# A change to a kernel

A Trainium2 kernel in Tile for eight cores. Each change is traced through the code before it is run; then its result is given, and at the end why.

## The inputs

From the reference program:

~~~python
kernel_name = 'mk_vit_tower_cls_d1_tok_img1024_r4_cda388'
~~~

The reference program's inputs, by name, type and shape, before any split over the cores:

~~~text
x: bfloat16 [32, 3, 96, 96]
cls_tok: bfloat16 [1, 1, 256]
L0_tok_W: bfloat16 [256, 768]
L0_tok_b: bfloat16 [256]
L0_attn_Wq: bfloat16 [256, 256]
L0_attn_Wk: bfloat16 [256, 256]
L0_attn_Wv: bfloat16 [256, 256]
L0_attn_Wo: bfloat16 [256, 256]
L0_attn_bo: bfloat16 [256]
L0_attn_betas: bfloat16 [1, 4, 1, 1]
L0_attn_mem: bfloat16 [4, 64, 64]
L0_attn_z: bfloat16 [4, 64, 1]
L0_ffn_shared_w1: bfloat16 [1024, 256]
L0_ffn_shared_w2: bfloat16 [256, 1024]
L0_ffn_experts_w1: bfloat16 [8, 1024, 256]
L0_ffn_experts_w2: bfloat16 [8, 256, 1024]
L0_ffn_gate_w: bfloat16 [8, 256]
~~~

## The kernel

This version passes the check below.

~~~python
from concourse import mybir
BF = mybir.dt.bfloat16
F32 = mybir.dt.float32
AF = mybir.ActivationFunctionType
ALU = mybir.AluOpType
AX = mybir.AxisListType
GROUPS = [list(range(8))]
def input_shard_spec():
    A = ("core_a", "core_b", "hbm")
    return {
        "x": (A, None, None, None),
        "L0_ffn_experts_w1": (A, None, None),
        "L0_ffn_experts_w2": (A, None, None),
        "L0_ffn_shared_w1": (A, None),
        "L0_ffn_shared_w2": (None, A),
    }
def kernel(tc, ins, outs):
    with tc.sbuf_pool(name="sb", bufs=1) as sb, tc.sbuf_pool(
        name="wk", bufs=2
    ) as wk, tc.sbuf_pool(name="fw", bufs=5) as fw, tc.psum_pool(
        name="pk", bufs=1
    ) as pk, tc.psum_pool(name="pw", bufs=6) as pw:
        body(tc, ins, outs, sb, wk, fw, pk, pw)
def body(tc, ins, outs, sb, wk, fw, pk, pw):
    nc = tc.nc
    T = 74
    NCH = 4
    NWARM = 9
    def work(shape, dt, name):
        return pw.tile(shape, dt, name=name, tag="w")
    locs = sb.tile([128, 512], BF, name="locs")
    loc = [sb.tile([128, 1024], BF, name=f"loc{c}") for c in range(NCH)]
    als = sb.tile([128, 8, 512], BF, name="als")
    al = [sb.tile([128, 8, 1024], BF, name=f"al{c}") for c in range(NCH)]
    og = [sb.tile([T, 8, 256], BF, name=f"og{p}") for p in range(2)]
    XK = [sb.tile([128, 2, 6, 96], BF, name=f"XK{p}") for p in range(2)]
    Wp = sb.tile([128, 2, 2, 1024], BF, name="Wp")
    w1 = sb.tile([128, 8, 256], BF, name="w1")
    w2 = sb.tile([128, 2, 1024], BF, name="w2")
    sw1 = sb.tile([128, 256], BF, name="sw1")
    sw2 = sb.tile([128, 2, 128], BF, name="sw2")
    wat = {n: sb.tile([128, 2, 256], BF, name="w_" + n) for n in ("Wq", "Wk", "Wv", "Wo")}
    bc2 = sb.tile([2, 256], BF, name="bc2")
    bo = sb.tile([1, 256], BF, name="bo")
    bet = sb.tile([T, 4], BF, name="bet")
    gwn = sb.tile([8, 256], BF, name="gwn")
    mzs = sb.tile([128, 2, 65], BF, name="mzs")
    MZ = sb.tile([128, 2, 130], F32, name="MZ")
    Ib = sb.tile([128, 128], BF, name="Ib")
    If = sb.tile([128, 128], F32, name="If")
    warm = sb.tile([128, 512], BF, name="warm")
    tiny = sb.tile([1, 2], F32, name="tiny")
    nc.vector.memset(warm[:].bitcast(F32), 0.0)
    nc.vector.memset(tiny[:], 0.0)
    nc.gpsimd.memset(Ib[:], 1.0)
    nc.gpsimd.affine_select(
        out=Ib[:], in_=Ib[:], pattern=[[-1, 128]], compare_op=ALU.is_equal,
        fill=0.0, base=0, channel_multiplier=1,
    )
    ind = sb.tile([2, 128], BF, name="ind")
    nc.gpsimd.memset(ind[:], 1.0)
    nc.gpsimd.affine_select(
        out=ind[:, 0:72], in_=ind[:, 0:72], pattern=[[0, 72]],
        compare_op=ALU.is_equal, fill=0.0, base=0, channel_multiplier=1,
    )
    nc.gpsimd.affine_select(
        out=ind[:, 72:128], in_=ind[:, 72:128], pattern=[[0, 56]],
        compare_op=ALU.is_equal, fill=0.0, base=-1, channel_multiplier=1,
    )
    xkf = [XK[p][32:64].rearrange("q i g w -> q (i g w)").bitcast(F32) for p in range(2)]
    nc.vector.memset(xkf[0], 0.0)
    nc.vector.memset(Wp[:, :, :, 760:1024], 0.0)
    nc.vector.memset(xkf[1], 0.0)
    nc.vector.memset(MZ[:], 0.0)
    wps_ = work([128, 512], F32, "warm_ps")
    for _ in range(NWARM):
        nc.tensor.matmul(wps_[:], warm[:, 0:128], warm[:], start=True, stop=True)
    x = ins["x"]
    def load_x(eng, b, c):
        eng.dma_start(
            out=XK[b // 2][16 * c : 16 * c + 16, b % 2],
            in_=x[b, c].rearrange("(gh i) w -> i gh w", i=16),
        )
    def load_a(eng, n):
        eng.dma_start(
            out=wat[n][:], in_=ins["L0_attn_" + n].rearrange("(m p) d -> p m d", p=128)
        )
    wps = ins["L0_tok_W"].rearrange("(m p) f -> p m f", p=128)
    nc.sync.dma_start(out=Wp[:, 0, 0, 0:768], in_=wps[:, 0])
    nc.scalar.dma_start(out=Wp[:, 1, 0, 0:768], in_=wps[:, 1])
    for c in range(3):
        load_x(nc.sync, 0, c)
        load_x(nc.scalar, 1, c)
    nc.gpsimd.dma_start(out=bc2[0:1], in_=ins["L0_tok_b"][None, :])
    nc.gpsimd.dma_start(out=bc2[1:2], in_=ins["cls_tok"][0])
    for c in range(3):
        load_x(nc.gpsimd, 2, c)
        load_x(nc.gpsimd, 3, c)
    nc.scalar.activation(tiny[:, 1:2], tiny[:, 0:1], AF.Exp)
    load_a(nc.sync, "Wq")
    load_a(nc.sync, "Wk")
    nc.sync.dma_start(out=sw1[:], in_=ins["L0_ffn_shared_w1"][:, :])
    nc.sync.dma_start(
        out=sw2[:], in_=ins["L0_ffn_shared_w2"].rearrange("(m p) h -> p m h", p=128)
    )
    w1v = ins["L0_ffn_experts_w1"][0].rearrange("(m p) d -> p m d", p=128)
    w2v = ins["L0_ffn_experts_w2"][0].rearrange("(k p) h -> p k h", p=128)
    nc.sync.dma_start(out=w1[:, 0:4], in_=w1v[:, 0:4])
    nc.sync.dma_start(out=w2[:, :, 0:512], in_=w2v[:, :, 0:512])
    load_a(nc.sync, "Wv")
    nc.sync.dma_start(out=w1[:, 4:8], in_=w1v[:, 4:8])
    nc.sync.dma_start(out=w2[:, :, 512:1024], in_=w2v[:, :, 512:1024])
    load_a(nc.sync, "Wo")
    nc.gpsimd.dma_start(
        out=mzs[:, :, 0:64], in_=ins["L0_attn_mem"].rearrange("(hp hh) d e -> (hh d) hp e", hh=2)
    )
    nc.gpsimd.dma_start(
        out=mzs[:, :, 64:65], in_=ins["L0_attn_z"].rearrange("(hp hh) d e -> (hh d) hp e", hh=2)
    )
    nc.gpsimd.dma_start(
        out=bet[:], in_=ins["L0_attn_betas"].rearrange("a h b c -> (a b c) h").to_broadcast([T, 4])
    )
    nc.gpsimd.dma_start(out=bo[:], in_=ins["L0_attn_bo"][None, :])
    nc.gpsimd.dma_start(out=gwn[:], in_=ins["L0_ffn_gate_w"][:, :])
    half = sb.tile([T, 1], F32, name="half")
    nc.vector.memset(half[:], -0.5)
    ones1 = sb.tile([1, T], BF, name="ones1")
    nc.vector.memset(ones1[:], 1.0)
    nc.scalar.copy(If[:], Ib[:])
    NEG = -1.0e30
    mk = sb.tile([T, T], BF, name="mk")
    nc.gpsimd.memset(mk[:], 0.0)
    def sel(lo, hi, step, op, base, cm, fill=NEG):
        nc.gpsimd.affine_select(
            out=mk[:, lo:hi], in_=mk[:, lo:hi], pattern=[[step, hi - lo]],
            compare_op=op, fill=fill, base=base, channel_multiplier=cm,
        )
    sel(0, 72, -1, ALU.is_ge, 0, 1)
    sel(0, 36, 0, ALU.is_ge, 35, -1)
    sel(0, 72, 0, ALU.is_ge, 71, -1)
    sel(72, 73, 0, ALU.is_ge, 35, -1)
    sel(72, 73, 0, ALU.not_equal, -72, 1, 0.0)
    sel(73, 74, 0, ALU.is_ge, -36, 1)
    sel(73, 74, 0, ALU.not_equal, -72, 1)
    iot_i = sb.tile([T, 8], mybir.dt.int32, name="iot_i")
    nc.gpsimd.iota(iot_i[:], pattern=[[1, 8]], base=0, channel_multiplier=0)
    iot = sb.tile([T, 8], F32, name="iot")
    nc.gpsimd.tensor_copy(iot[:], iot_i[:])
    g = sb.tile([T, 4], F32, name="g")
    g1 = sb.tile([T, 4], F32, name="g1")
    def prep_gates():
        eb = sb.tile([T, 4], F32, name="eb")
        nc.scalar.activation(eb[:], bet[:], AF.Exp, scale=-1.0)
        nc.vector.tensor_scalar(eb[:], eb[:], 1.0, None, ALU.add)
        nc.vector.reciprocal(g[:], eb[:])
        nc.vector.tensor_scalar(g1[:], g[:], -1.0, 1.0, ALU.mult, ALU.add)
        for hh in range(2):
            nc.vector.tensor_copy(
                MZ[64 * hh : 64 * hh + 64, :, 65 * hh : 65 * hh + 65],
                mzs[64 * hh : 64 * hh + 64],
            )
    gwT = sb.tile([128, 2, 8], F32, name="gwT")
    def prep_gw():
        gps = work([128, 2, 8], BF, "gw_ps")
        for k in range(2):
            nc.tensor.transpose(gps[:, k, :], gwn[:, k * 128 : k * 128 + 128], Ib[0:8, 0:8])
        nc.scalar.copy(gwT[:], gps[:])
    WpT = sb.tile([128, 8, 256], BF, name="WpT")
    def shift_w():
        nc.vector.tensor_copy(Wp[:, 0, 1, 0:760], Wp[:, 0, 0, 8:768])
        nc.scalar.copy(Wp[:, 1, 1, 0:760], Wp[:, 1, 0, 8:768])
    def shift_x(p):
        for i in range(2):
            nc.vector.tensor_copy(XK[p][64:112, i, :, 0:88], XK[p][0:48, i, :, 8:96])
    def prep_wp():
        for q in range(4):
            ps = work([128, 2, 256], BF, "wp_ps")
            for m in range(2):
                for j2 in range(2):
                    nc.tensor.transpose(
                        ps[:, j2, m * 128 : m * 128 + 128],
                        Wp[:, m].rearrange("p b f -> p (b f)")[:, q * 2 + j2 :: 16],
                        Ib[:],
                    )
            (nc.scalar.copy if q % 2 else nc.vector.tensor_copy)(WpT[:, 2 * q : 2 * q + 2], ps[:])
    WT = {}
    def prep_attn(n, eng):
        WT[n] = sb.tile([128, 2, 256], F32 if n in ("Wq", "Wk") else BF, name="T_" + n)
        ps = work([128, 2, 256], BF, "wa_ps")
        for k in range(2):
            for m in range(2):
                nc.tensor.transpose(
                    ps[:, k, m * 128 : m * 128 + 128], wat[n][:, m, k * 128 : k * 128 + 128], Ib[:]
                )
        eng(WT[n][:], ps[:])
    def prep_shared(eng):
        ps = work([128, 512], BF, "ws_ps")
        for k in range(2):
            nc.tensor.transpose(ps[:, k * 128 : k * 128 + 128], sw1[:, k * 128 : k * 128 + 128], Ib[:])
            nc.tensor.transpose(ps[:, 256 + k * 128 : 256 + k * 128 + 128], sw2[:, k, :], Ib[:])
        eng(locs[:], ps[:])
    def prep_chunk(c, half):
        if half == 0:
            prep_chunk.ps = work([128, 1024], BF, "wc_ps")
        ps = prep_chunk.ps
        for mm in range(2):
            m = 2 * c + mm
            for k in range(2):
                if half == 0:
                    nc.tensor.transpose(
                        ps[:, k * 256 + mm * 128 : k * 256 + mm * 128 + 128],
                        w1[:, m, k * 128 : k * 128 + 128], Ib[:],
                    )
                else:
                    nc.tensor.transpose(
                        ps[:, 512 + mm * 256 + k * 128 : 512 + mm * 256 + k * 128 + 128],
                        w2[:, k, m * 128 : m * 128 + 128], Ib[:],
                    )
        nc.scalar.copy(loc[c][:, 512 * half : 512 * half + 512], ps[:, 512 * half : 512 * half + 512])
    x2T = [sb.tile([128, 2, T], BF, name=f"x2T{p}") for p in range(2)]
    G = [sb.tile([128, 8, T], BF, name=f"G{p}") for p in range(2)]
    hps = [pk.tile([128, 404], F32, name=f"hp{p}") for p in range(2)]
    hp = [h[0:T, 0:256] for h in hps]
    yp = [h[:, 256:404].rearrange("p (k t) -> p k t", k=2) for h in hps]
    def attention(p):
        scs = []
        nc.tensor.matmul(
            hps[p][:, 0:256], ind[:], bc2[:], start=True, stop=False, skip_group_check=True
        )
        xv = XK[p][0:112].rearrange("q i g w -> q (i g w)")
        for jj in range(8):
            nc.tensor.matmul(
                hps[p][0:72, 0:256], xv[:, jj::16], WpT[0:112, jj, :],
                start=False, stop=(jj == 7), skip_group_check=True,
            )
        yield
        st = wk.tile([T, 6], F32, name="st")
        mv = wk.tile([T, 2], F32, name="mv")
        ve = wk.tile([T, 1], F32, name="ve")
        rs = wk.tile([T, 1], F32, name="rs")
        nc.vector.bn_stats(st[:], hp[p])
        yield
        nc.vector.bn_aggr(mv[:], st[:])
        nc.vector.tensor_scalar(ve[:], mv[:, 1:2], 1e-5, None, ALU.add)
        nc.gpsimd.tensor_tensor(rs[:], ve[:], half[:], ALU.pow)
        yield
        X = wk.tile([T, 256], F32, name="X")
        nc.vector.tensor_scalar(X[:], hp[p], mv[:, 0:1], rs[:], ALU.subtract, ALU.mult)
        yield
        xt = work([128, 2, T], F32, "xt_ps")
        for k in range(2):
            nc.tensor.transpose(xt[:, k, :], X[:, k * 128 : k * 128 + 128], If[0:T, 0:T])
        XTf = wk.tile([128, 2, T], F32, name="XTf")
        XTb = wk.tile([128, 2, T], BF, name="XTb")
        nc.vector.tensor_copy(XTf[:, 0], xt[:, 0])
        nc.scalar.copy(XTf[:, 1], xt[:, 1])
        nc.gpsimd.tensor_copy(XTb[:], XTf[:])
        yield
        qk = work([128, 4, T], F32, "qk_ps")
        for k in range(2):
            for a, n in enumerate(("Wq", "Wk")):
                for m in range(2):
                    nc.tensor.matmul(
                        qk[:, 2 * a + m, :], WT[n][:, k, m * 128 : m * 128 + 128], XTf[:, k, :],
                        start=(k == 0 and a == 0 and m == 0), stop=(k == 1), skip_group_check=True,
                    )
        for hh in range(2):
            sc = work([T, 2, T], F32, f"sc{hh}_ps")
            scs.append(sc)
            nc.tensor.matmul(
                sc[:], Ib[0:T, 0:T], mk[:].unsqueeze(1).to_broadcast([T, 2, T]),
                start=True, stop=False, skip_group_check=True,
            )
        yield
        qks = wk.tile([128, 4, T], F32, name="qks")
        nc.vector.tensor_copy(qks[:, 0:2], qk[:, 0:2])
        nc.scalar.copy(qks[:, 2:4], qk[:, 2:4])
        mn = wk.tile([128, 2, T], F32, name="mn")
        nc.gpsimd.tensor_scalar(mn[:], qks[:, 0:2, :], 0.0, None, ALU.min)
        mx = wk.tile([128, 2, T], F32, name="mx")
        nc.gpsimd.tensor_scalar(mx[:], qks[:, 0:2, :], 0.0, -1.0, ALU.max, ALU.add)
        yield
        for a in range(2):
            for hh in range(2):
                nc.tensor.matmul(
                    scs[hh][:, a, :], qks[64 * hh : 64 * hh + 64, a, :],
                    qks[64 * hh : 64 * hh + 64, 2 + a, :],
                    start=False, stop=(a == 1), skip_group_check=True,
                )
        vp = work([T, 4, 64], F32, "v_ps")
        for k in range(2):
            nc.tensor.matmul(vp[:], XTb[:, k, :], WT["Wv"][:, k, :], start=(k == 0), stop=(k == 1))
        th = wk.tile([128, 2, T], F32, name="th")
        nc.scalar.activation(th[:], mn[:], AF.Tanh, scale=0.5)
        e0 = wk.tile([128, 2, T], F32, name="e0")
        nc.scalar.activation(e0[:], mn[:], AF.Exp)
        nc.gpsimd.tensor_scalar(e0[:], e0[:], 1.0, 1.0, ALU.mult, ALU.add)
        yield
        nm = wk.tile([T, 4], F32, name="nm")
        sm = wk.tile([T, 4], F32, name="sm")
        P = wk.tile([T, 4, T], F32, name="P")
        for hh in range(2):
            nc.vector.tensor_reduce(
                nm[:, 2 * hh : 2 * hh + 2], scs[hh][:], AX.X, ALU.max, negate=True
            )
            for a in range(2):
                j = 2 * hh + a
                nc.scalar.activation(
                    P[:, j, :], scs[hh][:, a, :], AF.Exp,
                    bias=nm[:, j : j + 1], accum_out=sm[:, j : j + 1],
                )
        yield
        V = wk.tile([T, 4, 64], BF, name="V")
        nc.scalar.copy(V[:], vp[:])
        nt = wk.tile([128, 2, T], F32, name="nt")
        nc.vector.scalar_tensor_tensor(nt[:], th[:], 1.0, e0[:], ALU.subtract, ALU.mult)
        nc.vector.scalar_tensor_tensor(nt[:], nt[:], 4.0, e0[:], ALU.add, ALU.mult)
        sq = wk.tile([128, 2, T], F32, name="sq")
        nc.vector.scalar_tensor_tensor(sq[:], nt[:], 0.5, mx[:], ALU.mult, ALU.add)
        nd = work([T, 4, 65], F32, "nd_ps")
        for a in range(2):
            nc.tensor.matmul(
                nd[:, 2 * a : 2 * a + 2, :], sq[:, a, :], MZ[:, a, :], start=True, stop=True
            )
        yield
        rsm = wk.tile([T, 4], F32, name="rsm")
        nc.vector.reciprocal(rsm[:], sm[:])
        nc.vector.tensor_tensor(
            rsm[:].rearrange("p (hh hp) -> p hh hp", hh=2), rsm[:].rearrange("p (hh hp) -> p hh hp", hh=2),
            g1[:].rearrange("p (hp hh) -> p hh hp", hh=2), ALU.mult,
        )
        Pn = wk.tile([T, 4, T], BF, name="Pn")
        nc.vector.tensor_tensor(
            Pn[:], P[:], rsm[:].unsqueeze(2).to_broadcast([T, 4, T]), ALU.mult
        )
        yield
        pt = work([T, 4, T], BF, "pt_ps")
        for j in range(4):
            nc.tensor.transpose(pt[:, j, :], Pn[:, j, :], Ib[0:T, 0:T])
        PT = wk.tile([T, 4, T], BF, name="PT")
        nc.vector.tensor_copy(PT[:, 0:2], pt[:, 0:2])
        nc.scalar.copy(PT[:, 2:4], pt[:, 2:4])
        yield
        dn = wk.tile([T, 4], F32, name="dn")
        nc.vector.tensor_scalar(dn[:].unsqueeze(2), nd[:, :, 64:65], 1e-6, None, ALU.add)
        nc.vector.reciprocal(dn[:], dn[:])
        nc.vector.tensor_tensor(dn[:], dn[:], g[:], ALU.mult)
        A = wk.tile([T, 4, 64], BF, name="A")
        nc.vector.tensor_tensor(
            A[:], nd[:, :, 0:64], dn[:].unsqueeze(2).to_broadcast([T, 4, 64]), ALU.mult
        )
        at = work([128, 2, T], F32, "at_ps")
        for a in range(2):
            for hh in range(2):
                nc.tensor.matmul(
                    at[64 * hh : 64 * hh + 64, a, :], V[:, 2 * a + hh, :], PT[:, 2 * hh + a, :],
                    start=(a == 0), stop=False, skip_group_check=True,
                )
        yield
        for a in range(2):
            nc.tensor.matmul(
                at[:, a, :], A[:, 2 * a : 2 * a + 2, :], Ib[0:T, 0:T],
                start=False, stop=(a == 1), skip_group_check=True,
            )
        nc.tensor.matmul(hp[p], ones1[:], bo[:], start=False, stop=False, skip_group_check=True)
        oT = wk.tile([128, 2, T], BF, name="oT")
        nc.vector.tensor_copy(oT[:, 0], at[:, 0])
        nc.scalar.copy(oT[:, 1], at[:, 1])
        yield
        for k in range(2):
            nc.tensor.matmul(
                hp[p], oT[:, k, :], WT["Wo"][:, k, :], start=False, stop=(k == 1),
                skip_group_check=True,
            )
        st = wk.tile([T, 6], F32, name="st")
        mv = wk.tile([T, 2], F32, name="mv")
        ve = wk.tile([T, 1], F32, name="ve")
        rs = wk.tile([T, 1], F32, name="rs")
        nb = wk.tile([T, 1], F32, name="nb")
        nc.vector.bn_stats(st[:], hp[p])
        yield
        nc.vector.bn_aggr(mv[:], st[:])
        nc.vector.tensor_scalar(ve[:], mv[:, 1:2], 1e-5, None, ALU.add)
        nc.gpsimd.tensor_tensor(rs[:], ve[:], half[:], ALU.pow)
        yield
        X2b = wk.tile([T, 256], BF, name="X2b")
        X2 = wk.tile([T, 256], F32, name="X2")
        nc.vector.tensor_scalar(nb[:], mv[:, 0:1], rs[:], -1.0, ALU.mult, ALU.mult)
        nc.vector.tensor_scalar(X2b[:], hp[p], mv[:, 0:1], rs[:], ALU.subtract, ALU.mult)
        nc.scalar.activation(X2[:], hp[p], AF.Identity, bias=nb[:], scale=rs[:])
        x2p = work([128, 2, T], BF, "x2_ps")
        for k in range(2):
            nc.tensor.transpose(x2p[:, k, :], X2b[:, k * 128 : k * 128 + 128], Ib[0:T, 0:T])
        nc.vector.tensor_copy(x2T[p][:], x2p[:])
        yield
        x2q = work([128, 2, T], F32, "x2q_ps")
        for k in range(2):
            nc.tensor.transpose(x2q[:, k, :], X2[:, k * 128 : k * 128 + 128], If[0:T, 0:T])
        x2f = wk.tile([128, 2, T], F32, name="x2f")
        nc.vector.tensor_copy(x2f[:], x2q[:])
        yield
        lg = work([T, 8], F32, "lg_ps")
        for k in range(2):
            nc.tensor.matmul(lg[:], x2f[:, k, :], gwT[:, k, :], start=(k == 0), stop=(k == 1))
        lgs = wk.tile([T, 8], F32, name="lgs")
        nc.vector.tensor_copy(lgs[:], lg[:])
        m8 = wk.tile([T, 8], F32, name="m8")
        i8 = wk.tile([T, 8], mybir.dt.uint32, name="i8")
        pr = wk.tile([T, 4], F32, name="pr")
        i8f = wk.tile([T, 2], F32, name="i8f")
        nc.vector.max(m8[:], lgs[:])
        nc.vector.tensor_tensor(pr[:, 2:3], m8[:, 0:1], m8[:, 1:2], ALU.subtract)
        nc.scalar.activation(pr[:, 3:4], pr[:, 2:3], AF.Tanh, scale=0.5)
        nc.vector.max_index(i8[:], m8[:], lgs[:])
        nc.vector.tensor_copy(i8f[:], i8[:, 0:2])
        yield
        nc.vector.tensor_scalar(pr[:, 0:1], pr[:, 3:4], 0.5, 0.5, ALU.mult, ALU.add)
        nc.vector.tensor_scalar(pr[:, 1:2], pr[:, 3:4], -0.5, 0.5, ALU.mult, ALU.add)
        wa = wk.tile([T, 8], F32, name="wa")
        wb = wk.tile([T, 8], F32, name="wb")
        wg = wk.tile([T, 8], BF, name="wg")
        nc.vector.tensor_scalar(wa[:], iot[:], i8f[:, 0:1], pr[:, 0:1], ALU.is_equal, ALU.mult)
        nc.vector.tensor_scalar(wb[:], iot[:], i8f[:, 1:2], pr[:, 1:2], ALU.is_equal, ALU.mult)
        nc.vector.tensor_tensor(wg[:], wa[:], wb[:], ALU.add)
        yield
        for e4 in range(2):
            gp = work([128, 4, T], F32, "g_ps")
            for e in range(4):
                nc.tensor.matmul(
                    gp[:, e, :], wg[:, e4 * 4 + e : e4 * 4 + e + 1].to_broadcast([T, 128]),
                    Ib[0:T, 0:T], start=True, stop=True,
                )
            nc.scalar.copy(G[p][:, e4 * 4 : e4 * 4 + 4], gp[:])
        yield
    def unit(p, kind, i):
        tl = []
        if kind < 0:
            for r in range(4 * i, 4 * i + 4):
                tl.append(
                    (
                        [als[:, r, k * 128 : k * 128 + 128] for k in range(2)],
                        [als[:, r, 256 + k * 128 : 256 + k * 128 + 128] for k in range(2)],
                    )
                )
        else:
            a = al[kind]
            for e in (2 * i, 2 * i + 1):
                for s in range(2):
                    tl.append(
                        (
                            [a[:, e, k * 256 + s * 128 : k * 256 + s * 128 + 128] for k in range(2)],
                            [
                                a[:, e, 512 + s * 256 + k * 128 : 512 + s * 256 + k * 128 + 128]
                                for k in range(2)
                            ],
                        )
                    )
        return [p, kind, i, tl, None]
    def stage1(un):
        p, kind, i, tl, _ = un
        ps = work([128, 4, T], F32, "f_ps")
        for s in range(4):
            for k in range(2):
                nc.tensor.matmul(ps[:, s, :], tl[s][0][k], x2T[p][:, k, :], start=(k == 0), stop=(k == 1))
        h = fw.tile([128, 4, T], BF, name="hid")
        nc.scalar.activation(h[:], ps[:], AF.Silu)
        if kind >= 0:
            hg = fw.tile([128, 4, T], BF, name="hidg")
            nc.vector.tensor_tensor(
                hg[:].rearrange("p (e s) t -> p e s t", e=2),
                h[:].rearrange("p (e s) t -> p e s t", e=2),
                G[p][:, 2 * i : 2 * i + 2].unsqueeze(2).to_broadcast([128, 2, 2, T]),
                ALU.mult,
            )
            h = hg
        un[4] = h
    def stage2(un, last):
        p, kind, i, tl, h = un
        for s in range(4):
            for k in range(2):
                nc.tensor.matmul(
                    yp[p][:, k, :], tl[s][1][k], h[:, s, :],
                    start=False, stop=(last and s == 3 and k == 1), skip_group_check=True,
                )
    ob = [sb.tile([T, 256], BF, name=f"ob{p}") for p in range(2)]
    ov = outs[0].rearrange("(r p i) t d -> p i t r d", p=2, i=2)
    def finish(p, cc):
        yT = wk.tile([128, 2, T], BF, name="yT")
        nc.vector.tensor_copy(yT[:], yp[p])
        for k in range(2):
            nc.tensor.matmul(
                hps[p][0:T, k * 128 : k * 128 + 128], yT[:, k, :], Ib[:],
                start=False, stop=(k == 1), skip_group_check=True,
            )
        nc.vector.tensor_copy(ob[p][:], hp[p])
        inc = cc.remote_dma_broadcast_einops(
            og[p][:], ob[p][:], remote_sem=cc.sems[1 + NCH + p], repeat="R p f -> S p R f"
        )
        cc.wait_inc(cc.sems[1 + NCH + p], inc, acquire=[og[p][:]])
        nc.sync.dma_start(out=ov[p, 0, 1:37], in_=og[p][0:36])
        nc.scalar.dma_start(out=ov[p, 1, 1:37], in_=og[p][36:72])
        nc.sync.dma_start(out=ov[p, :, 0], in_=og[p][72:74])
    with tc.collective(
        replica_groups=GROUPS,
        shared_outs=[als[:]] + [a[:] for a in al] + [o[:] for o in og],
        sems=1 + NCH + 2,
    ) as cc:
        def send(i):
            dst, src = (als, locs) if i == 0 else (al[i - 1], loc[i - 1])
            inc = cc.remote_dma_broadcast_einops(
                dst[:], src[:], remote_sem=cc.sems[i], repeat="R p f -> S p R f"
            )
            cc.wait_inc(cc.sems[i], inc, acquire=[dst[:]])
        A = [attention(0), attention(1)]
        shift_x(0)
        shift_w()
        prep_wp()
        fill = [
            lambda: prep_attn("Wq", nc.vector.tensor_copy),
            lambda: prep_attn("Wk", nc.scalar.copy),
            lambda: shift_x(1),
            lambda: (prep_shared(nc.scalar.copy), send(0)),
            lambda: prep_chunk(0, 0),
            lambda: (prep_chunk(0, 1), send(1)),
            prep_gates,
            lambda: prep_attn("Wv", nc.scalar.copy),
            lambda: prep_chunk(1, 0),
            lambda: (prep_chunk(1, 1), send(2)),
            lambda: prep_attn("Wo", nc.scalar.copy),
            prep_gw,
            lambda: prep_chunk(2, 0),
            lambda: (prep_chunk(2, 1), send(3)),
            lambda: prep_chunk(3, 0),
            lambda: (prep_chunk(3, 1), send(4)),
        ]
        per_step = [2, 1, 2, 1, 0, 1, 1, 1, 0, 1, 0, 1, 1, 1, 1, 1, 1]
        LAG = 1
        def adv(p):
            next(A[p], None)
        fi = 0
        for step in range(24):
            adv(0)
            for _ in range(per_step[step] if step < len(per_step) else 0):
                if fi < len(fill):
                    fill[fi]()
                    fi += 1
            if step >= LAG:
                adv(1)
        order = [(-1, 0), (-1, 1)]
        units = []
        for c in range(-1, NCH):
            for p in range(2):
                for i in range(2 if c < 0 else 4):
                    units.append(unit(p, c, i))
        LA = 3
        lastof = {0: None, 1: None}
        for n, un in enumerate(units):
            lastof[un[0]] = n
        for n in range(len(units) + LA):
            if n < len(units):
                stage1(units[n])
            if n >= LA:
                m = n - LA
                stage2(units[m], lastof[units[m][0]] == m)
                if lastof[units[m][0]] == m:
                    finish(units[m][0], cc)
~~~

## The check

Each version is built for the chip and then run in the instruction-level simulator with its race detector on. The run must end, and the outputs must be finite and agree with the reference within bounds. A version can fail by a data race, a semaphore race, a deadlock, NaN or inf, wrong values, a read of memory that it has not written, or a refusal by the build. The simulator fills memory that was never written with NaN and refuses most reads of bytes that still belong to an earlier tile. Tile gives a tile its slot at its first write; tiles of one tag take their slots in the order in which the code first writes them, while other ready work may be reordered; a deadlock over slots is found when the kernel is built.

## Change 1, to the kernel above

~~~diff
--- before.py
+++ after.py
@@ -5,6 +5,11 @@
 ALU = mybir.AluOpType
 AX = mybir.AxisListType
 GROUPS = [list(range(8))]
+PLAN = (
+    "0ff" "f0" "f0" "1f" "0f" "01" "0" "1ff" "0" "1" "0f" "f1" "0" "1" "0" "10" "1f" "0"
+    "10" "1f0" "0f" "0f1" "0f1" "0f1" "0u1" "0u1" "u01" "u01" "u1" "u1" "u1" "u1" "u1"
+    "uuuuuuuuuuuuuuuuuuuuuuuuuuuuuuu"
+)
 def input_shard_spec():
     A = ("core_a", "core_b", "hbm")
     return {
@@ -48,6 +53,7 @@
     MZ = sb.tile([128, 2, 130], F32, name="MZ")
     Ib = sb.tile([128, 128], BF, name="Ib")
     If = sb.tile([128, 128], F32, name="If")
+    hps = [pk.tile([128, 404], F32, name=f"hp{p}") for p in range(2)]
     warm = sb.tile([128, 512], BF, name="warm")
     tiny = sb.tile([1, 2], F32, name="tiny")
     nc.vector.memset(warm[:].bitcast(F32), 0.0)
@@ -57,16 +63,6 @@
         out=Ib[:], in_=Ib[:], pattern=[[-1, 128]], compare_op=ALU.is_equal,
         fill=0.0, base=0, channel_multiplier=1,
     )
-    ind = sb.tile([2, 128], BF, name="ind")
-    nc.gpsimd.memset(ind[:], 1.0)
-    nc.gpsimd.affine_select(
-        out=ind[:, 0:72], in_=ind[:, 0:72], pattern=[[0, 72]],
-        compare_op=ALU.is_equal, fill=0.0, base=0, channel_multiplier=1,
-    )
-    nc.gpsimd.affine_select(
-        out=ind[:, 72:128], in_=ind[:, 72:128], pattern=[[0, 56]],
-        compare_op=ALU.is_equal, fill=0.0, base=-1, channel_multiplier=1,
-    )
     xkf = [XK[p][32:64].rearrange("q i g w -> q (i g w)").bitcast(F32) for p in range(2)]
     nc.vector.memset(xkf[0], 0.0)
     nc.vector.memset(Wp[:, :, :, 760:1024], 0.0)
@@ -75,6 +71,10 @@
     wps_ = work([128, 512], F32, "warm_ps")
     for _ in range(NWARM):
         nc.tensor.matmul(wps_[:], warm[:, 0:128], warm[:], start=True, stop=True)
+    for p in range(2):
+        nc.tensor.matmul(
+            hps[p][:], warm[:, 0:128], warm[:, 0:404], start=True, stop=False, skip_group_check=True
+        )
     x = ins["x"]
     def load_x(eng, b, c):
         eng.dma_start(
@@ -86,47 +86,57 @@
             out=wat[n][:], in_=ins["L0_attn_" + n].rearrange("(m p) d -> p m d", p=128)
         )
     wps = ins["L0_tok_W"].rearrange("(m p) f -> p m f", p=128)
+    w1v = ins["L0_ffn_experts_w1"][0].rearrange("(m p) d -> p m d", p=128)
+    w2v = ins["L0_ffn_experts_w2"][0].rearrange("(k p) h -> p k h", p=128)
     nc.sync.dma_start(out=Wp[:, 0, 0, 0:768], in_=wps[:, 0])
     nc.scalar.dma_start(out=Wp[:, 1, 0, 0:768], in_=wps[:, 1])
     for c in range(3):
         load_x(nc.sync, 0, c)
         load_x(nc.scalar, 1, c)
-    nc.gpsimd.dma_start(out=bc2[0:1], in_=ins["L0_tok_b"][None, :])
-    nc.gpsimd.dma_start(out=bc2[1:2], in_=ins["cls_tok"][0])
     for c in range(3):
         load_x(nc.gpsimd, 2, c)
         load_x(nc.gpsimd, 3, c)
     nc.scalar.activation(tiny[:, 1:2], tiny[:, 0:1], AF.Exp)
     load_a(nc.sync, "Wq")
     load_a(nc.sync, "Wk")
+    nc.gpsimd.dma_start(out=bc2[0:1], in_=ins["L0_tok_b"][None, :])
+    nc.gpsimd.dma_start(out=bc2[1:2], in_=ins["cls_tok"][0])
     nc.sync.dma_start(out=sw1[:], in_=ins["L0_ffn_shared_w1"][:, :])
     nc.sync.dma_start(
         out=sw2[:], in_=ins["L0_ffn_shared_w2"].rearrange("(m p) h -> p m h", p=128)
     )
-    w1v = ins["L0_ffn_experts_w1"][0].rearrange("(m p) d -> p m d", p=128)
-    w2v = ins["L0_ffn_experts_w2"][0].rearrange("(k p) h -> p k h", p=128)
     nc.sync.dma_start(out=w1[:, 0:4], in_=w1v[:, 0:4])
     nc.sync.dma_start(out=w2[:, :, 0:512], in_=w2v[:, :, 0:512])
     load_a(nc.sync, "Wv")
+    nc.sync.dma_start(
+        out=mzs[:, :, 0:64], in_=ins["L0_attn_mem"].rearrange("(hp hh) d e -> (hh d) hp e", hh=2)
+    )
+    nc.sync.dma_start(
+        out=mzs[:, :, 64:65], in_=ins["L0_attn_z"].rearrange("(hp hh) d e -> (hh d) hp e", hh=2)
+    )
+    nc.sync.dma_start(
+        out=bet[:], in_=ins["L0_attn_betas"].rearrange("a h b c -> (a b c) h").to_broadcast([T, 4])
+    )
     nc.sync.dma_start(out=w1[:, 4:8], in_=w1v[:, 4:8])
     nc.sync.dma_start(out=w2[:, :, 512:1024], in_=w2v[:, :, 512:1024])
     load_a(nc.sync, "Wo")
-    nc.gpsimd.dma_start(
-        out=mzs[:, :, 0:64], in_=ins["L0_attn_mem"].rearrange("(hp hh) d e -> (hh d) hp e", hh=2)
-    )
-    nc.gpsimd.dma_start(
-        out=mzs[:, :, 64:65], in_=ins["L0_attn_z"].rearrange("(hp hh) d e -> (hh d) hp e", hh=2)
-    )
-    nc.gpsimd.dma_start(
-        out=bet[:], in_=ins["L0_attn_betas"].rearrange("a h b c -> (a b c) h").to_broadcast([T, 4])
-    )
-    nc.gpsimd.dma_start(out=bo[:], in_=ins["L0_attn_bo"][None, :])
-    nc.gpsimd.dma_start(out=gwn[:], in_=ins["L0_ffn_gate_w"][:, :])
+    nc.sync.dma_start(out=gwn[:], in_=ins["L0_ffn_gate_w"][:, :])
+    nc.sync.dma_start(out=bo[:], in_=ins["L0_attn_bo"][None, :])
+    ind = sb.tile([2, 128], BF, name="ind")
+    nc.gpsimd.memset(ind[:], 1.0)
+    nc.gpsimd.affine_select(
+        out=ind[:, 0:72], in_=ind[:, 0:72], pattern=[[0, 72]],
+        compare_op=ALU.is_equal, fill=0.0, base=0, channel_multiplier=1,
+    )
+    nc.gpsimd.affine_select(
+        out=ind[:, 72:128], in_=ind[:, 72:128], pattern=[[0, 56]],
+        compare_op=ALU.is_equal, fill=0.0, base=-1, channel_multiplier=1,
+    )
     half = sb.tile([T, 1], F32, name="half")
     nc.vector.memset(half[:], -0.5)
     ones1 = sb.tile([1, T], BF, name="ones1")
     nc.vector.memset(ones1[:], 1.0)
-    nc.scalar.copy(If[:], Ib[:])
+    nc.gpsimd.tensor_copy(If[:], Ib[:])
     NEG = -1.0e30
     mk = sb.tile([T, T], BF, name="mk")
     nc.gpsimd.memset(mk[:], 0.0)
@@ -165,10 +175,10 @@
         for k in range(2):
             nc.tensor.transpose(gps[:, k, :], gwn[:, k * 128 : k * 128 + 128], Ib[0:8, 0:8])
         nc.scalar.copy(gwT[:], gps[:])
-    WpT = sb.tile([128, 8, 256], BF, name="WpT")
+    WpT = [sb.tile([128, 2, 256], BF, name=f"WpT{q}") for q in range(4)]
     def shift_w():
         nc.vector.tensor_copy(Wp[:, 0, 1, 0:760], Wp[:, 0, 0, 8:768])
-        nc.scalar.copy(Wp[:, 1, 1, 0:760], Wp[:, 1, 0, 8:768])
+        nc.vector.tensor_copy(Wp[:, 1, 1, 0:760], Wp[:, 1, 0, 8:768])
     def shift_x(p):
         for i in range(2):
             nc.vector.tensor_copy(XK[p][64:112, i, :, 0:88], XK[p][0:48, i, :, 8:96])
@@ -182,7 +192,7 @@
                         Wp[:, m].rearrange("p b f -> p (b f)")[:, q * 2 + j2 :: 16],
                         Ib[:],
                     )
-            (nc.scalar.copy if q % 2 else nc.vector.tensor_copy)(WpT[:, 2 * q : 2 * q + 2], ps[:])
+            (nc.scalar.copy if q % 2 else nc.vector.tensor_copy)(WpT[q][:], ps[:])
     WT = {}
     def prep_attn(n, eng):
         WT[n] = sb.tile([128, 2, 256], F32 if n in ("Wq", "Wk") else BF, name="T_" + n)
@@ -218,21 +228,18 @@
                     )
         nc.scalar.copy(loc[c][:, 512 * half : 512 * half + 512], ps[:, 512 * half : 512 * half + 512])
     x2T = [sb.tile([128, 2, T], BF, name=f"x2T{p}") for p in range(2)]
-    G = [sb.tile([128, 8, T], BF, name=f"G{p}") for p in range(2)]
-    hps = [pk.tile([128, 404], F32, name=f"hp{p}") for p in range(2)]
+    G = [[sb.tile([128, 4, T], BF, name=f"G{p}{h}") for h in range(2)] for p in range(2)]
     hp = [h[0:T, 0:256] for h in hps]
     yp = [h[:, 256:404].rearrange("p (k t) -> p k t", k=2) for h in hps]
     def attention(p):
         scs = []
-        nc.tensor.matmul(
-            hps[p][:, 0:256], ind[:], bc2[:], start=True, stop=False, skip_group_check=True
-        )
         xv = XK[p][0:112].rearrange("q i g w -> q (i g w)")
         for jj in range(8):
             nc.tensor.matmul(
-                hps[p][0:72, 0:256], xv[:, jj::16], WpT[0:112, jj, :],
-                start=False, stop=(jj == 7), skip_group_check=True,
-            )
+                hps[p][0:72, 0:256], xv[:, jj::16], WpT[jj // 2][0:112, jj % 2, :],
+                start=False, stop=False, skip_group_check=True,
+            )
+        nc.tensor.matmul(hp[p], ind[:, 0:T], bc2[:], start=False, stop=True, skip_group_check=True)
         yield
         st = wk.tile([T, 6], F32, name="st")
         mv = wk.tile([T, 2], F32, name="mv")
@@ -252,17 +259,16 @@
             nc.tensor.transpose(xt[:, k, :], X[:, k * 128 : k * 128 + 128], If[0:T, 0:T])
         XTf = wk.tile([128, 2, T], F32, name="XTf")
         XTb = wk.tile([128, 2, T], BF, name="XTb")
-        nc.vector.tensor_copy(XTf[:, 0], xt[:, 0])
-        nc.scalar.copy(XTf[:, 1], xt[:, 1])
+        nc.vector.tensor_copy(XTf[:], xt[:])
         nc.gpsimd.tensor_copy(XTb[:], XTf[:])
         yield
-        qk = work([128, 4, T], F32, "qk_ps")
-        for k in range(2):
-            for a, n in enumerate(("Wq", "Wk")):
-                for m in range(2):
+        qk = [work([128, 2, T], F32, f"{n}_ps") for n in "qk"]
+        for a, n in enumerate(("Wq", "Wk")):
+            for m in range(2):
+                for k in range(2):
                     nc.tensor.matmul(
-                        qk[:, 2 * a + m, :], WT[n][:, k, m * 128 : m * 128 + 128], XTf[:, k, :],
-                        start=(k == 0 and a == 0 and m == 0), stop=(k == 1), skip_group_check=True,
+                        qk[a][:, m, :], WT[n][:, k, m * 128 : m * 128 + 128], XTf[:, k, :],
+                        start=(k == 0), stop=(k == 1),
                     )
         for hh in range(2):
             sc = work([T, 2, T], F32, f"sc{hh}_ps")
@@ -272,19 +278,20 @@
                 start=True, stop=False, skip_group_check=True,
             )
         yield
-        qks = wk.tile([128, 4, T], F32, name="qks")
-        nc.vector.tensor_copy(qks[:, 0:2], qk[:, 0:2])
-        nc.scalar.copy(qks[:, 2:4], qk[:, 2:4])
+        qs = wk.tile([128, 2, T], F32, name="qs")
+        ks = wk.tile([128, 2, T], F32, name="ks")
+        nc.vector.tensor_copy(qs[:], qk[0][:])
+        nc.scalar.copy(ks[:], qk[1][:])
         mn = wk.tile([128, 2, T], F32, name="mn")
-        nc.gpsimd.tensor_scalar(mn[:], qks[:, 0:2, :], 0.0, None, ALU.min)
+        nc.gpsimd.tensor_scalar(mn[:], qs[:], 0.0, None, ALU.min)
         mx = wk.tile([128, 2, T], F32, name="mx")
-        nc.gpsimd.tensor_scalar(mx[:], qks[:, 0:2, :], 0.0, -1.0, ALU.max, ALU.add)
+        nc.gpsimd.tensor_scalar(mx[:], qs[:], 0.0, -1.0, ALU.max, ALU.add)
         yield
         for a in range(2):
             for hh in range(2):
                 nc.tensor.matmul(
-                    scs[hh][:, a, :], qks[64 * hh : 64 * hh + 64, a, :],
-                    qks[64 * hh : 64 * hh + 64, 2 + a, :],
+                    scs[hh][:, a, :], qs[64 * hh : 64 * hh + 64, a, :],
+                    ks[64 * hh : 64 * hh + 64, a, :],
                     start=False, stop=(a == 1), skip_group_check=True,
                 )
         vp = work([T, 4, 64], F32, "v_ps")
@@ -338,8 +345,7 @@
         for j in range(4):
             nc.tensor.transpose(pt[:, j, :], Pn[:, j, :], Ib[0:T, 0:T])
         PT = wk.tile([T, 4, T], BF, name="PT")
-        nc.vector.tensor_copy(PT[:, 0:2], pt[:, 0:2])
-        nc.scalar.copy(PT[:, 2:4], pt[:, 2:4])
+        nc.vector.tensor_copy(PT[:], pt[:])
         yield
         dn = wk.tile([T, 4], F32, name="dn")
         nc.vector.tensor_scalar(dn[:].unsqueeze(2), nd[:, :, 64:65], 1e-6, None, ALU.add)
@@ -364,8 +370,7 @@
             )
         nc.tensor.matmul(hp[p], ones1[:], bo[:], start=False, stop=False, skip_group_check=True)
         oT = wk.tile([128, 2, T], BF, name="oT")
-        nc.vector.tensor_copy(oT[:, 0], at[:, 0])
-        nc.scalar.copy(oT[:, 1], at[:, 1])
+        nc.vector.tensor_copy(oT[:], at[:])
         yield
         for k in range(2):
             nc.tensor.matmul(
@@ -402,16 +407,14 @@
         lg = work([T, 8], F32, "lg_ps")
         for k in range(2):
             nc.tensor.matmul(lg[:], x2f[:, k, :], gwT[:, k, :], start=(k == 0), stop=(k == 1))
-        lgs = wk.tile([T, 8], F32, name="lgs")
-        nc.vector.tensor_copy(lgs[:], lg[:])
         m8 = wk.tile([T, 8], F32, name="m8")
         i8 = wk.tile([T, 8], mybir.dt.uint32, name="i8")
         pr = wk.tile([T, 4], F32, name="pr")
         i8f = wk.tile([T, 2], F32, name="i8f")
-        nc.vector.max(m8[:], lgs[:])
+        nc.vector.max(m8[:], lg[:])
         nc.vector.tensor_tensor(pr[:, 2:3], m8[:, 0:1], m8[:, 1:2], ALU.subtract)
         nc.scalar.activation(pr[:, 3:4], pr[:, 2:3], AF.Tanh, scale=0.5)
-        nc.vector.max_index(i8[:], m8[:], lgs[:])
+        nc.vector.max_index(i8[:], m8[:], lg[:])
         nc.vector.tensor_copy(i8f[:], i8[:, 0:2])
         yield
         nc.vector.tensor_scalar(pr[:, 0:1], pr[:, 3:4], 0.5, 0.5, ALU.mult, ALU.add)
@@ -430,7 +433,7 @@
                     gp[:, e, :], wg[:, e4 * 4 + e : e4 * 4 + e + 1].to_broadcast([T, 128]),
                     Ib[0:T, 0:T], start=True, stop=True,
                 )
-            nc.scalar.copy(G[p][:, e4 * 4 : e4 * 4 + 4], gp[:])
+            (nc.scalar.copy if e4 else nc.vector.tensor_copy)(G[p][e4][:], gp[:])
         yield
     def unit(p, kind, i):
         tl = []
@@ -469,7 +472,7 @@
             nc.vector.tensor_tensor(
                 hg[:].rearrange("p (e s) t -> p e s t", e=2),
                 h[:].rearrange("p (e s) t -> p e s t", e=2),
-                G[p][:, 2 * i : 2 * i + 2].unsqueeze(2).to_broadcast([128, 2, 2, T]),
+                G[p][i // 2][:, 2 * (i % 2) : 2 * (i % 2) + 2].unsqueeze(2).to_broadcast([128, 2, 2, T]),
                 ALU.mult,
             )
             h = hg
@@ -533,34 +536,29 @@
             lambda: prep_chunk(3, 0),
             lambda: (prep_chunk(3, 1), send(4)),
         ]
-        per_step = [2, 1, 2, 1, 0, 1, 1, 1, 0, 1, 0, 1, 1, 1, 1, 1, 1]
-        LAG = 1
-        def adv(p):
-            next(A[p], None)
-        fi = 0
-        for step in range(24):
-            adv(0)
-            for _ in range(per_step[step] if step < len(per_step) else 0):
-                if fi < len(fill):
-                    fill[fi]()
-                    fi += 1
-            if step >= LAG:
-                adv(1)
-        order = [(-1, 0), (-1, 1)]
         units = []
         for c in range(-1, NCH):
             for p in range(2):
                 for i in range(2 if c < 0 else 4):
                     units.append(unit(p, c, i))
-        LA = 3
-        lastof = {0: None, 1: None}
-        for n, un in enumerate(units):
-            lastof[un[0]] = n
-        for n in range(len(units) + LA):
-            if n < len(units):
-                stage1(units[n])
-            if n >= LA:
-                m = n - LA
-                stage2(units[m], lastof[units[m][0]] == m)
-                if lastof[units[m][0]] == m:
-                    finish(units[m][0], cc)
+        LA = 4
+        last = {un[0]: n for n, un in enumerate(units)}
+        nu = 0
+        fi = 0
+        for tok in PLAN:
+            if tok in "01":
+                next(A[int(tok)], None)
+            elif tok == "f":
+                fill[fi]()
+                fi += 1
+            elif tok == "u":
+                if nu < len(units):
+                    stage1(units[nu])
+                if nu >= LA and nu - LA < len(units):
+                    un = units[nu - LA]
+                    stage2(un, last[un[0]] == nu - LA)
+                    if last[un[0]] == nu - LA:
+                        finish(un[0], cc)
+                nu += 1
+        assert fi == len(fill) and next(A[0], None) is None and next(A[1], None) is None
+        assert nu == len(units) + LA
~~~

### Trace

1. Hunks in order. A `PLAN` string is added. `hps` moves up. `ind` moves below the loads. Two zero matmuls start `hps[0:2]` over 404 columns. DMAs are reordered, `mzs`, `bet`, `gwn` and `bo` to sync. `If` is copied on gpsimd. `WpT` becomes four tiles and `shift_w` is all Vector. `G` becomes 2x2 tiles. The bias matmul comes last without `start`. `qk` and `qks` are split in two. Several paired copies merge. `lgs` is dropped, so `max` and `max_index` read PSUM. `G` copies and reads use `[e4]` and `[i // 2]`. The step loop is replaced by a walk over `PLAN`, with `LA = 4`.

2. Accumulator start. Does `hps` keep correct bits when the bias matmul no longer starts it? `nc.tensor.matmul(hps[p][:], warm[:, 0:128], warm[:, 0:404], start=True, ...)` writes zeros on 128 partitions and 404 columns, 1616 bytes, one bank. The Trainium skill's PSUM page states that the first matmul clears the bank's bits in the quadrants it writes and then sets them on its columns. Later `start=False` matmuls add onto 0. Columns 256:404, used by `yp`, now hold zero with bits set, so they accumulate too. `warm` is memset before it. Row 72 and 73 of `hp` get only `ind[:, 0:T]` times `bc2`, as intended: columns 0:72 select row 0, 72:74 select row 1. This closes.

3. Operand rules. `If` on gpsimd is SBUF to SBUF. `max(m8, lg)` has one PSUM input. `max_index(i8, m8, lg)` has `m8` in SBUF and `lg` in PSUM, again one PSUM tensor. Split `qk[a]` tiles: each column group runs k=0 with start, then k=1, before the next m starts; clearing bits over the bank then harms no unfinished sum. `WpT[jj // 2][0:112, jj % 2, :]` matches `WpT[q]` holding pair 2q, 2q+1. `G[p][i // 2][:, 2*(i%2) : ...+2]` maps expert 2i correctly: i=3 gives half 1, slots 2:4, experts 6 and 7. No fault here.

4. Token counts. Characters `f`: "0ff" 2, "f0" 3, "f0" 4, "1f" 5, "0f" 6, "1ff" 8, "0f" 9, "f1" 10, "1f" 11, "1f0" 12, "0f" 13, three "0f1" 16. The `fill` list has 16 entries. Units: 4 for c=-1 and 8 for each of four chunks, 36; with `LA` 4 the plan needs 40 `u`. Second line has 4 + 5 = 9, the third 31. Total 40. The asserts hold. Note that `next(A[0], None) is None` is true even for a live generator, because a bare `yield` yields None; it proves nothing about order.

5. Segments of `attention`, by yields: 1 hp matmuls, 2 bn_stats, 3 pow, 4 X, 5 XT, 6 qk and mask, 7 qs/ks, 8 scores, v, th, e0, 9 P, 10 nd, 11 Pn, 12 PT, 13 at, 14 oT, 15 Wo and bn_stats, 16 pow, 17 X2b and `nc.vector.tensor_copy(x2T[p][:], x2p[:])`, 18 x2f, 19 logits, 20 wg, 21 G. So `x2T[p]` exists after the 17th advance of p, and `G[p]` after the 21st.

6. Fill against advances. `Wq`, `Wk` (f0, f1) precede the 6th `0`. `shift_x(1)` is f2 and the first `1` follows it. Gates are f6, before segment 10. `Wv` is f7, before the 8th `0`. `Wo` is f10, before the 15th `0`. `gw` is f11, before the 19th. `send(0)` is f3 and `send(4)` is f15, both before the first `u`. All weight reads have their writer earlier in the code.

7. PSUM slots, six of tag "w". The crowded place: after the 9th `0`, v of p=0 is live; the 6th `1` adds q, k, sc0, sc1, making 5. The 10th `0` first reads v out and then takes nd: 5 again. The 8th `1` leaves nd, sc0, sc1, v, and `Wo` makes 5; the 12th `0` takes pt after `Wo` is copied: 5. Chunk tiles open at f4, f8, f12, f14 and close one `f` later, with at most a segment or two between. For f8 to f9, sc0, sc1 and v are live beside it, 4. No slot cycle appears. `hid` with 5 buffers: at `u` number n, stage1 makes unit n while n-4 to n-1 are live, five in all, and stage2 of n-4 comes after. Enough.

8. Do the `u` tokens come after the advances that produce their inputs? Unit order is c, then p, then i: units 0, 1 are (p=0, kind -1); 2, 3 are (p=1, kind -1); 4 to 7 p=0 chunk 0; 8 to 11 p=1 chunk 0.
   Zeros up to line one: 12. Line two: "10" 13, "1f0" 14, "0f" 15, "0f1" 16, 17, 18, "0u1" 19 then u0, "0u1" 20 then u1. Unit 0 reads `x2T[0]` after 19 advances, good.
   Ones: line one "1f" 1, "01" 2, "1ff" 3, "1" 4, "f1" 5, "1" 6, "10" 7, "1f" 8. Line two: "10" 9, "1f0" 10, three "0f1" 11, 12, 13, "0u1" 14, "0u1" 15.
   The next token is "u01": u2 runs first, with only 15 advances of p=1.

9. What u2 does: `stage1(units[2])` issues `nc.tensor.matmul(ps[:, s, :], tl[s][0][k], x2T[p][:, k, :], ...)` with p=1. `x2T[1]` is a persistent `sb` tile, and its only writer is the segment 17 copy, which the code emits at the 17th `1`. After 15 advances not even segment 16 has been traced. The next "u01" runs u3 with 16 advances, still before the write; the write follows inside that same token's `1`. So eight matmuls of unit 2 and eight of unit 3 read `x2T[1]` before any write in program order. Tile takes dependencies from the traced order, so the later copy can only be ordered after these reads, never before. Could the old tracing hide this? There the whole step loop finished before the first `stage1`. No memset of `x2T` exists either.

10. Remaining `u`. u4 to u7 read `G[0]` after the 21st `0`, which is in the first "u01"; fine. u8 comes with 17 + 4 = 21 ones, so `G[1]` is written. Only units 2 and 3 are misplaced.

11. Weighing. The early read of `x2T[1]` is certain on every schedule, since the trace order fixes it. Downstream effects would be NaN through Silu into `yp[1]`, but the unwritten read is met first, whether at the build, where the tile has no slot yet, or in the simulator. A build cycle or plain NaN are the less likely labels. The forecast is failure by a read of memory never written.

Verdict before the run: it reads memory that it has not written, or goes out of bounds (chance of passing: 4 in 100).

### Result

The version read memory that it had not written, or went out of bounds.

~~~text
concourse.bass_interp.WorkerFailure: Worker process crashed during simulation: 2 (exit code 1), 4 (exit code 1), 5 (exit code 1), 7 (exit code 1), 8 (exit code 1)
Worker 2 raised RuntimeError: Attempt to read data for sbuf tensor x2T1_238 (id: 53) accessed memory that's uninitialized
(The other workers' errors are in this exception's `raised`, and on stderr.)
~~~

## Trying a fix

Step 9 found it: the message's `x2T1` is `x2T[1]`, read by units 2 and 3 in the two `"u01"` tokens, after 15 and 16 of the 17 `1` advances needed. The repair must put both `u` characters after the 17th `1`, leaving all counts unchanged.

~~~diff
--- before.py
+++ after.py
@@ -8,5 +8,5 @@
 PLAN = (
     "0ff" "f0" "f0" "1f" "0f" "01" "0" "1ff" "0" "1" "0f" "f1" "0" "1" "0" "10" "1f" "0"
-    "10" "1f0" "0f" "0f1" "0f1" "0f1" "0u1" "0u1" "u01" "u01" "u1" "u1" "u1" "u1" "u1"
+    "10" "1f0" "0f" "0f1" "0f1" "0f1" "0u1" "0u1" "01" "01uu" "u1" "u1" "u1" "u1" "u1"
     "uuuuuuuuuuuuuuuuuuuuuuuuuuuuuuu"
 )
~~~

Units 2 and 3 now follow the `1` advance that writes `x2T[1]`. The plan still has 40 `u`, 16 `f` and 22 advances per generator; units 4 and 8 still follow `G[0]` and `G[1]`. The moved units each hold one PSUM tile briefly, and five `hid` buffers still suffice. What remains is a fault the crash hid, such as `max_index` reading PSUM or the zero-started accumulators; both look sound. Chance of passing: 88 in 100.

The patched version passed the check.

The run confirms that the patched version passes the check; it was not run on a chip. The patch cures the fault: `"01" "01uu"` puts the two units directly after the 17th `1`. It gives up only their earlier places: unit 2 stood before the 21st `0` and the 16th `1`, unit 3 before the 22nd `0` and the 17th `1`. No hunk was tested alone. Every other read of `x2T` and `G` already follows its writer, so no other token needs mending.

## Why change 1 failed

Tile takes dependencies from traced order, so a copy traced after a read cannot be placed before it, and the simulator refuses most reads of unwritten bytes, these matmul reads of `x2T[1]` included. In the kernel before change 1 the 24-step loop finished before the first `stage1`, so all 17 advances came first.

A chip would be harmed too (not run): the `stage1` matmuls would use whatever bytes lay there, and `stage2` would add what came of them into `yp[1]`.

The trace in hindsight. The forecast of the failure was right, and by the right cause. Steps 8 and 9 decided it and hold: the count of the advances of p=1 before `units[2]`, and the place of the sole writer.

The first result settles step 11's doubt over where the read would be met: in simulation, since the build went through. Its message does not name the reading instruction. The patched version, with its 40 `u`, 16 `f` and 22 advances of each generator, passed with only the two units moved. That agrees with step 10, that units 2 and 3 alone were misplaced, and with step 7, that no slot cycle appears. It proves no single hunk by itself. Step 11's remark that the build might object was a guess.

To carry over. When a hand-written token string interleaves generators with consumers, count each generator's advances at every consumer token, and compare them with the segment that writes what that consumer's index reads. Asserts on final counts do not check this order.
